# A change to a kernel

A Trainium2 kernel in Tile. Each change is traced through the code before it is run; then its result is given, and at the end why.

## The kernel

This version passes the check below.

~~~python
import math
from contextlib import ExitStack
import numpy as np
import concourse.bass as bass
import concourse.tile as tile
from concourse import mybir
from concourse.masks import make_identity
from concourse._compat import with_exitstack
F32 = mybir.dt.float32
BF16 = mybir.dt.bfloat16
U32 = mybir.dt.uint32
AF = mybir.ActivationFunctionType
ALU = mybir.AluOpType
AX = mybir.AxisListType
PSUM = bass.MemoryType.PSUM
P = 128
BANK = 512
LN_EPS = 1e-5
TINY = 1e-15
MAXNORM = float(np.float32(1.0 - 1e-3))
ZMAX = float(np.float32(1.0 - 1e-5))
NEG_LN_UMIN = -math.log(1.0 - ZMAX * ZMAX)
DIST_MIN = 1e-13
SERIES_BELOW = 0.04
def spans(start, stop, step):
    return [(a, min(a + step, stop)) for a in range(start, stop, step)]
@with_exitstack
def gnn_stack(ctx: ExitStack, tc: tile.TileContext, t, out: bass.AP):
    nc = tc.nc
    N, D = t["x"].shape
    assert D == P
    NT = -(-N // P)
    NFULL = N // P
    rows = [min(P, N - i * P) for i in range(NT)]
    adj, adjT = t["adj"], t["adjT"]
    const = ctx.enter_context(tc.tile_pool(name="const", bufs=1))
    keep = ctx.enter_context(tc.tile_pool(name="keep", bufs=1))
    ident = const.tile([P, P], F32, name="ident")
    make_identity(nc, ident)
    def weight(name, k0=0):
        w = const.tile([P, D], F32, name=f"w_{name}_{k0}")
        nc.sync.dma_start(out=w, in_=t[name][k0:k0 + P, :])
        return w
    def column(name):
        c = const.tile([P, 1], F32, name=f"col_{name}")
        nc.sync.dma_start(out=c, in_=t[name].rearrange("(p o) -> p o", o=1))
        return c
    def across(name):
        n = t[name].shape[0]
        r = const.tile([P, n], F32, name=f"row_{name}")
        nc.gpsimd.dma_start(out=r, in_=t[name].partition_broadcast(P))
        return r
    x = keep.tile([P, NT, D], F32, name="x")
    nc.vector.memset(x[:, NT - 1, :], 0.0)
    if NFULL:
        nc.sync.dma_start(out=x[:, :NFULL, :], in_=t["x"][:NFULL * P, :].rearrange("(n p) d -> p n d", p=P))
    if NFULL < NT:
        nc.sync.dma_start(out=x[:rows[-1], NT - 1, :], in_=t["x"][NFULL * P:, :])
    def wide(v, n=D):
        return v[:, :, None].to_broadcast([v.shape[0], v.shape[1], n])
    def over_tiles(r, n=NT, p=P):
        return r[:p, None, :].to_broadcast([p, n, r.shape[1]])
    def groups():
        g = [(a, b, P) for a, b in spans(0, NFULL, BANK // D)]
        if NFULL < NT:
            g.append((NFULL, NT, rows[-1]))
        return g
    class Values:
        def __init__(self, pool, tag):
            self.pool, self.tag, self.n = pool, tag, 0
        def new(self, like=None):
            self.n += 1
            shape = [P, NT] if like is None else list(like.shape)
            return self.pool.tile(shape, F32, name=f"{self.tag}{self.n}")
        def tt(self, a, b, op):
            o = self.new(a)
            nc.vector.tensor_tensor(o, a, b, op=op)
            return o
        def mul(self, a, b):
            return self.tt(a, b, ALU.mult)
        def add(self, a, b):
            return self.tt(a, b, ALU.add)
        def ts(self, a, s1, op0, s2=None, op1=ALU.bypass):
            o = self.new(a)
            nc.vector.tensor_scalar(o, a, s1, s2, op0=op0, op1=op1)
            return o
        def act(self, a, func, **kw):
            o = self.new(a)
            nc.scalar.activation(o, a, func, **kw)
            return o
        def recip(self, a):
            o = self.new(a)
            nc.vector.reciprocal(o, a)
            return o
        def sqrt(self, a):
            s = self.act(a, AF.Sqrt)
            q = self.mul(a, self.recip(s))
            return self.ts(self.add(s, q), 0.5, ALU.mult)
        def norm(self, sq):
            return self.sqrt(self.ts(sq, TINY * TINY, ALU.max))
        def shrink(self, n):
            return self.ts(self.recip(self.ts(n, TINY, ALU.max)), MAXNORM, ALU.mult, 1.0, ALU.min)
        def artanh_over(self, z):
            zc = self.ts(z, ZMAX, ALU.min)
            q = self.recip(self.ts(zc, -1.0, ALU.mult, 1.0, ALU.add))
            q = self.mul(self.ts(zc, 1.0, ALU.add), q)
            a = self.ts(self.act(q, AF.Ln), 0.5, ALU.mult)
            f = self.mul(a, self.recip(z))
            s = self.mul(z, z)
            p = self.ts(s, 1.0 / 9.0, ALU.mult, 1.0 / 7.0, ALU.add)
            for c in (1.0 / 5.0, 1.0 / 3.0, 1.0):
                p = self.ts(self.mul(p, s), c, ALU.add)
            m = self.ts(s, SERIES_BELOW, ALU.is_lt)
            nc.vector.copy_predicated(f, m.bitcast(U32), p)
            return f
        def rowsum(self, src):
            o = self.new()
            nc.vector.tensor_reduce(o, src, AX.X, ALU.add)
            return o
    def scaled(dst, src, v):
        nc.vector.tensor_tensor(dst, src, wide(v), op=ALU.mult)
    def layernorm(dst, src, tmp, V):
        mu = V.ts(V.rowsum(src), 1.0 / D, ALU.mult)
        nc.vector.tensor_tensor(dst, src, wide(mu), op=ALU.subtract)
        nc.scalar.activation(tmp, dst, AF.Square)
        sd = V.sqrt(V.ts(V.rowsum(tmp), 1.0 / D, ALU.mult, LN_EPS, ALU.add))
        scaled(dst, dst, V.recip(sd))
    def affine(dst, g, b):
        nc.vector.tensor_tensor(dst, dst, over_tiles(g), op=ALU.mult)
        nc.vector.tensor_tensor(dst, dst, over_tiles(b), op=ALU.add)
    def transposed(dst, src, psum):
        for n, (a, b, r) in enumerate(groups()):
            ps = psum.tile([P, BANK], F32, name="ps")
            for i in range(a, b):
                nc.tensor.transpose(ps[:, (i - a) * P:(i - a) * P + r], src[:r, i, :], ident[:r, :r])
            w = (b - a - 1) * P + r
            (nc.scalar.copy if n % 2 else nc.vector.tensor_copy)(dst[:, a * P:a * P + w], ps[:, :w])
    def linear_T(dst, w, src, psum, bias=None):
        for a, b in spans(0, N, BANK):
            ps = psum.tile([P, BANK], F32, name="ps")
            nc.tensor.matmul(ps[:, :b - a], w, src[:, a:b], start=True, stop=True)
            if bias is None:
                nc.vector.tensor_copy(dst[:, a:b], ps[:, :b - a])
            else:
                nc.scalar.activation(dst[:, a:b], ps[:, :b - a], AF.Identity, bias=bias)
    def linear_rows(dst, terms, psum, bias=None):
        nc.vector.memset(dst[:, NT - 1, :], 0.0)
        for a, b, r in groups():
            ps = psum.tile([P, BANK // D, D], F32, name="ps")
            for i in range(a, b):
                for k, (src, w) in enumerate(terms):
                    nc.tensor.matmul(ps[:r, i - a, :], src[:, i * P:i * P + r], w,
                                     start=k == 0, stop=k == len(terms) - 1)
            if bias is None:
                nc.vector.tensor_copy(dst[:r, a:b, :], ps[:r, :b - a, :])
            else:
                nc.vector.tensor_tensor(dst[:r, a:b, :], ps[:r, :b - a, :], over_tiles(bias, b - a, r), op=ALU.add)
    with ExitStack() as l0:
        wp = l0.enter_context(tc.tile_pool(name="l0", bufs=1))
        aggT = wp.tile([P, N], F32, name="aggT")
        xT = wp.tile([P, N], F32, name="xT")
        msg_s, msg_d = weight("L0_msg_wT", 0), weight("L0_msg_wT", P)
        upd_x, upd_a = weight("L0_upd_wT", 0), weight("L0_upd_wT", P)
        msg_b = column("L0_gnn_msg_b")
        upd_b, ln_w, ln_b = across("L0_gnn_upd_b"), across("L0_gnn_ln_w"), across("L0_gnn_ln_b")
        with ExitStack() as msg:
            mp = msg.enter_context(tc.tile_pool(name="msg", bufs=1))
            ap_ = msg.enter_context(tc.tile_pool(name="adjrows", bufs=2))
            gp = msg.enter_context(tc.tile_pool(name="gelu", bufs=3))
            psum = msg.enter_context(tc.tile_pool(name="ps_l0", bufs=2, space=PSUM))
            pbc = msg.enter_context(tc.tile_pool(name="ps_bc", bufs=2, space=PSUM))
            RG = 32
            sel = mp.tile([3 * RG, RG], BF16, name="sel")
            nc.vector.tensor_add(sel, ident[:3 * RG, 0:RG], ident[:3 * RG, RG:2 * RG])
            nc.vector.tensor_add(sel, sel, ident[:3 * RG, 2 * RG:3 * RG])
            sT = mp.tile([P, N], F32, name="sT")
            dT = mp.tile([P, N], F32, name="dT")
            transposed(xT, x, psum)
            linear_T(sT, msg_s, xT, psum, bias=msg_b)
            linear_T(dT, msg_d, xT, psum)
            HALF = -(-N // 2)
            halves = spans(0, N, HALF)
            part = mp.tile([P, N, len(halves)], F32, name="part")
            for g0 in range(0, N, RG):
                r0 = min(g0, N - RG)
                a = ap_.tile([3 * RG, N], F32, name="a")
                for k in range(3):
                    nc.sync.dma_start(out=a[k * RG:(k + 1) * RG, :], in_=adj[r0:r0 + RG, :])
                s = ap_.tile([3 * RG, N], BF16, name="s")
                nc.gpsimd.tensor_copy(s, a)
                for n in (2 * RG, RG):
                    nc.gpsimd.tensor_tensor(a[:n, :], a[:n, :], s[:n, :], op=ALU.subtract)
                    nc.gpsimd.tensor_copy(s[:n, :], a[:n, :])
                for i in range(g0, min(g0 + RG, N)):
                    one = sel[:, i - r0:i - r0 + 1].to_broadcast([3 * RG, P])
                    g = gp.tile([P, N], F32, name="g")
                    nc.scalar.activation(g, dT, AF.Gelu, bias=sT[:, i:i + 1])
                    for h, (b0, b1) in enumerate(halves):
                        bc = pbc.tile([P, HALF], F32, name="bc")
                        for c0, c1 in spans(b0, b1, BANK):
                            nc.tensor.matmul(bc[:, c0 - b0:c1 - b0], one, s[:, c0:c1], start=True, stop=True)
                        nc.vector.scalar_tensor_tensor(
                            g[:, b0:b1], g[:, b0:b1], 1.0, bc[:, :b1 - b0], op0=ALU.mult, op1=ALU.mult,
                            accum_out=part[:, i, h:h + 1])
            nc.vector.tensor_add(aggT, part[:, :, 0], part[:, :, 1])
        with ExitStack() as upd:
            rp = upd.enter_context(tc.tile_pool(name="upd", bufs=1))
            psum = upd.enter_context(tc.tile_pool(name="ps_upd", bufs=4, space=PSUM))
            V = Values(rp, "v0_")
            h = rp.tile([P, NT, D], F32, name="h")
            tmp = rp.tile([P, NT, D], F32, name="tmp")
            linear_rows(h, [(xT, upd_x), (aggT, upd_a)], psum, bias=upd_b)
            nc.scalar.activation(h, h, AF.Gelu)
            nc.vector.tensor_add(h, h, x)
            layernorm(h, h, tmp, V)
            affine(h, ln_w, ln_b)
            nc.vector.tensor_add(x, x, h)
            layernorm(x, x, tmp, V)
    with ExitStack() as l1:
        wp = l1.enter_context(tc.tile_pool(name="l1", bufs=1))
        stream = l1.enter_context(tc.tile_pool(name="adj1", bufs=3))
        xT = wp.tile([P, N], F32, name="xT")
        qT = wp.tile([P, N], F32, name="qT")
        kT = wp.tile([P, N], F32, name="kT")
        aggT = wp.tile([P, N], F32, name="aggT")
        mrow = wp.tile([P, NT, D], F32, name="mrow")
        w_msg, w_q, w_k = weight("L1_gnn_W_msg"), weight("L1_gnn_W_q"), weight("L1_gnn_W_k")
        upd_x, upd_a = weight("L1_gnn_W_upd", 0), weight("L1_gnn_W_upd", P)
        msg_bc, msg_br = column("L1_gnn_b_msg"), across("L1_gnn_b_msg")
        gate_b = across("L1_gnn_gate_bias")
        upd_b, gamma, beta = across("L1_gnn_b_upd"), across("L1_gnn_ln_gamma"), across("L1_gnn_ln_beta")
        with ExitStack() as pre:
            pp = pre.enter_context(tc.tile_pool(name="pre1", bufs=1))
            psum = pre.enter_context(tc.tile_pool(name="ps_pre1", bufs=4, space=PSUM))
            mT = pp.tile([P, N], F32, name="mT")
            transposed(xT, x, psum)
            linear_T(mT, w_msg, xT, psum, bias=msg_bc)
            linear_T(qT, w_q, mT, psum)
            linear_T(kT, w_k, mT, psum)
            linear_rows(mrow, [(xT, w_msg)], psum, bias=msg_br)
        with ExitStack() as att:
            gp = att.enter_context(tc.tile_pool(name="gates", bufs=2))
            pacc = att.enter_context(tc.tile_pool(name="ps_agg1", bufs=1, space=PSUM))
            plog = att.enter_context(tc.tile_pool(name="ps_log", bufs=2, space=PSUM))
            acc = pacc.tile([P, N], F32, name="acc")
            for j, r in enumerate(rows):
                at = stream.tile([P, N], F32, name="at")
                nc.sync.dma_start(out=at[:r, :], in_=adjT[j * P:j * P + r, :])
                w = gp.tile([P, N], F32, name="w")
                for a, b in spans(0, N, BANK):
                    lg = plog.tile([P, BANK], F32, name="lg")
                    nc.tensor.matmul(lg[:r, :b - a], kT[:, j * P:j * P + r], qT[:, a:b], start=True, stop=True)
                    nc.scalar.activation(w[:r, a:b], lg[:r, :b - a], AF.Sigmoid, bias=gate_b[:r, :],
                                         scale=1.0 / math.sqrt(D))
                nc.vector.tensor_mul(w[:r, :], w[:r, :], at[:r, :])
                nc.vector.tensor_mul(w[:r, :], w[:r, :], at[:r, :])
                for a, b in spans(0, N, BANK):
                    nc.tensor.matmul(acc[:, a:b], mrow[:r, j, :], w[:r, a:b], start=j == 0, stop=j == NT - 1)
            for a, b in spans(0, N, BANK):
                nc.vector.tensor_copy(aggT[:, a:b], acc[:, a:b])
        with ExitStack() as upd:
            rp = upd.enter_context(tc.tile_pool(name="upd1", bufs=1))
            psum = upd.enter_context(tc.tile_pool(name="ps_upd1", bufs=4, space=PSUM))
            V = Values(rp, "v1_")
            h = rp.tile([P, NT, D], F32, name="h")
            tmp = rp.tile([P, NT, D], F32, name="tmp")
            linear_rows(h, [(xT, upd_x), (aggT, upd_a)], psum, bias=upd_b)
            nc.vector.tensor_relu(h, h)
            layernorm(h, h, tmp, V)
            affine(h, gamma, beta)
            nc.vector.tensor_add(x, x, h)
            layernorm(x, x, tmp, V)
    with ExitStack() as l2:
        wp = l2.enter_context(tc.tile_pool(name="l2", bufs=1))
        V = Values(wp, "v2_")
        h = wp.tile([P, NT, D], F32, name="h")
        w_T, bias = weight("L2_WT"), across("L2_gnn_b")
        att_l, att_r, att_b = across("L2_gnn_att_wl"), across("L2_gnn_att_wr"), across("L2_gnn_att_b")
        def mobius_add(dst, a, y, sumv, aa, yy, tmp):
            nc.vector.tensor_tensor(sumv, a, y, op=ALU.add)
            nc.scalar.activation(tmp, sumv, AF.Square)
            ss = V.rowsum(tmp)
            ba = V.ts(aa, -1.0, ALU.mult, 1.0, ALU.add)
            by = V.ts(yy, -1.0, ALU.mult, 1.0, ALU.add)
            den = V.add(ss, V.mul(ba, by))
            rden = V.recip(V.ts(den, TINY, ALU.max))
            scaled(tmp, a, V.mul(ss, rden))
            scaled(dst, sumv, V.mul(ba, rden))
            nc.vector.tensor_add(dst, dst, tmp)
        with ExitStack() as pre:
            pp = pre.enter_context(tc.tile_pool(name="pre2", bufs=1))
            psum = pre.enter_context(tc.tile_pool(name="ps_pre2", bufs=4, space=PSUM))
            xT = pp.tile([P, N], F32, name="xT")
            u = pp.tile([P, NT, D], F32, name="u")
            tmp = pp.tile([P, NT, D], F32, name="tmp")
            sv = pp.tile([P, NT, D], F32, name="sv")
            yb = pp.tile([P, NT, D], F32, name="yb")
            def squares(src):
                nc.scalar.activation(tmp, src, AF.Square)
                return V.rowsum(tmp)
            transposed(xT, x, psum)
            n0 = V.norm(squares(x))
            s0 = V.shrink(n0)
            xn = V.ts(V.mul(n0, s0), TINY, ALU.max)
            linear_rows(u, [(xT, w_T)], psum)
            scaled(u, u, s0)
            q = squares(u)
            mxn = V.norm(q)
            th = V.act(V.mul(mxn, V.artanh_over(xn)), AF.Tanh)
            k1 = V.mul(V.mul(th, V.recip(mxn)), V.shrink(th))
            scaled(u, u, k1)
            uu = V.mul(q, V.mul(k1, k1))
            bsq = pp.tile([P, D], F32, name="bsq")
            nc.scalar.activation(bsq, bias, AF.Square)
            bs = V.new(bias[:, 0:1])
            nc.vector.tensor_reduce(bs, bsq, AX.X, ALU.add)
            bn = V.norm(bs)
            bth = V.act(bn, AF.Tanh)
            bk = V.mul(V.mul(bth, V.recip(bn)), V.shrink(bth))
            by = pp.tile([P, D], F32, name="by")
            nc.vector.tensor_scalar(by, bias, bk, None, op0=ALU.mult)
            nc.vector.tensor_copy(yb, over_tiles(by))
            mobius_add(h, u, yb, sv, uu, squares(yb), tmp)
            scaled(h, h, V.shrink(V.norm(squares(h))))
            x2 = squares(h)
            bv = V.ts(x2, -1.0, ALU.mult, 1.0, ALU.add)
            lnb = V.act(bv, AF.Ln)
            f = V.artanh_over(V.norm(x2))
            score = []
            for w in (att_l, att_r):
                nc.vector.tensor_tensor(tmp, h, over_tiles(w), op=ALU.mult)
                score.append(V.mul(f, V.rowsum(tmp)))
            sl = V.ts(score[0], att_b, ALU.add)
            sr = score[1]
        VT = wp.tile([P, N], F32, name="VT")
        MT = wp.tile([2, N], F32, name="MT")
        with ExitStack() as att:
            ap2 = att.enter_context(tc.tile_pool(name="pairs1", bufs=1))
            hT = ap2.tile([P, N], F32, name="hT")
            bB = ap2.tile([P, N], F32, name="bB")
            lnB = ap2.tile([P, N], F32, name="lnB")
            slB = ap2.tile([P, N], F32, name="slB")
            aux = [ap2.tile([2, N], F32, name=f"aux{k}") for k in range(2)]
            xz = ap2.tile([P, NT, 2], F32, name="xz")
            oz = ap2.tile([P, 2], F32, name="oz")
            nc.vector.memset(xz, 0.0)
            nc.vector.tensor_copy(xz[:, :, 0], x2)
            nc.vector.memset(oz[:, 0:1], 0.0)
            nc.vector.memset(oz[:, 1:2], 1.0)
            with tc.tile_pool(name="ps_tr2", bufs=4, space=PSUM) as psum:
                transposed(hT, h, psum)
                pair = [ap2.tile([P, NT, 2], F32, name=f"pair{k}") for k in range(2)]
                for k in range(2):
                    nc.vector.memset(pair[k], 1.0)
                    nc.vector.tensor_scalar(pair[k][:, :, k], x2, -0.5, None, op0=ALU.mult)
                jobs = [(dst, P, lambda i, r, v=v: v[:r, i:i + 1].to_broadcast([r, P]))
                        for dst, v in ((bB, bv), (lnB, lnb), (slB, sl))]
                jobs += [(aux[k], 2, lambda i, r, k=k: pair[k][:r, i, :]) for k in range(2)]
                for dst, m, src in jobs:
                    for n, (a, b, r) in enumerate(groups()):
                        ps = psum.tile([P, BANK], F32, name="ps")
                        for i in range(a, b):
                            nc.tensor.transpose(ps[:m, (i - a) * P:(i - a) * P + r], src(i, r), ident[:r, :r])
                        w = (b - a - 1) * P + r
                        (nc.scalar.copy if n % 2 else nc.vector.tensor_copy)(dst[:, a * P:a * P + w], ps[:m, :w])
            CW = -(-N // 3)
            ep = att.enter_context(tc.tile_pool(name="pairs", bufs=2))
            stream = att.enter_context(tc.tile_pool(name="adj2", bufs=3))
            pacc = att.enter_context(tc.tile_pool(name="ps_acc2", bufs=1, space=PSUM))
            pg = att.enter_context(tc.tile_pool(name="ps_g", bufs=2, space=PSUM))
            for c0, c1 in spans(0, N, CW):
                cw = c1 - c0
                accV = pacc.tile([P, CW], F32, name="accV")
                accM = pacc.tile([2, CW], F32, name="accM")
                for j, r in enumerate(rows):
                    j0 = j * P
                    at = stream.tile([P, CW], F32, name="at")[:r, :cw]
                    nc.sync.dma_start(out=at, in_=adjT[j0:j0 + r, c0:c1])
                    gram = pg.tile([P, CW], F32, name="gram")
                    for a, b in spans(0, cw, BANK):
                        nc.tensor.matmul(gram[:r, a:b], hT[:, j0:j0 + r], hT[:, c0 + a:c0 + b], start=True, stop=False)
                        nc.tensor.matmul(gram[:r, a:b], aux[0][:, j0:j0 + r], aux[1][:, c0 + a:c0 + b],
                                         start=False, stop=True)
                    def work(name):
                        return ep.tile([P, CW], F32, name=name)[:r, :cw]
                    dist, den, tq, y, e, v, s2, p = (
                        work(n) for n in ("dist", "den", "tq", "y", "e", "v", "s2", "p"))
                    nc.vector.tensor_scalar(dist, gram[:r, :cw], -2.0, DIST_MIN, op0=ALU.mult, op1=ALU.max)
                    nc.vector.scalar_tensor_tensor(den, bB[:r, c0:c1], bv[:r, j:j + 1], dist,
                                                   op0=ALU.mult, op1=ALU.add)
                    nc.gpsimd.tensor_mul(tq, dist, den)
                    nc.scalar.activation(y, tq, AF.Ln)
                    nc.scalar.activation(y, y, AF.Exp, scale=-0.5)
                    nc.scalar.activation(e, y, AF.Square)
                    nc.vector.tensor_mul(e, e, tq)
                    nc.vector.scalar_tensor_tensor(y, e, 3.0, y, op0=ALU.subtract, op1=ALU.mult)
                    nc.vector.scalar_tensor_tensor(dist, dist, -1.0, y, op0=ALU.mult, op1=ALU.mult)
                    nc.scalar.activation(s2, dist, AF.Square, scale=0.5)
                    nc.vector.tensor_scalar(e, dist, 2.0 * ZMAX, None, op0=ALU.min)
                    nc.scalar.activation(e, e, AF.Ln, bias=1.0, scale=0.5)
                    nc.scalar.activation(v, den, AF.Ln)
                    nc.vector.scalar_tensor_tensor(v, v, lnb[:r, j:j + 1], lnB[:r, c0:c1],
                                                   op0=ALU.subtract, op1=ALU.subtract)
                    nc.gpsimd.tensor_scalar(v, v, NEG_LN_UMIN, 0.0, op0=ALU.min, op1=ALU.max)
                    nc.vector.scalar_tensor_tensor(v, e, 2.0, v, op0=ALU.mult, op1=ALU.add)
                    nc.gpsimd.tensor_scalar(p, s2, 1.0 / 9.0, 1.0 / 7.0, op0=ALU.mult, op1=ALU.add)
                    nc.gpsimd.tensor_mul(p, p, s2)
                    nc.vector.scalar_tensor_tensor(p, p, 1.0 / 5.0, s2, op0=ALU.add, op1=ALU.mult)
                    nc.vector.scalar_tensor_tensor(p, p, 1.0 / 3.0, s2, op0=ALU.add, op1=ALU.mult)
                    nc.vector.scalar_tensor_tensor(p, p, 1.0, dist, op0=ALU.add, op1=ALU.mult)
                    nc.gpsimd.tensor_scalar(s2, s2, SERIES_BELOW, None, op0=ALU.is_lt)
                    nc.vector.copy_predicated(v, s2.bitcast(U32), p)
                    wt = tq
                    nc.scalar.activation(wt, slB[:r, c0:c1], AF.Sigmoid, bias=sr[:r, j:j + 1])
                    nc.gpsimd.tensor_mul(wt, wt, at)
                    nc.gpsimd.tensor_mul(wt, wt, y)
                    nc.vector.tensor_mul(wt, wt, v)
                    nc.vector.tensor_mul(den, den, wt)
                    for a, b in spans(0, cw, BANK):
                        nc.tensor.matmul(accV[:, a:b], h[:r, j, :], wt[:, a:b], start=j == 0, stop=j == NT - 1)
                        nc.tensor.matmul(accM[:, a:b], xz[:r, j, :], wt[:, a:b], start=j == 0, stop=False)
                        nc.tensor.matmul(accM[:, a:b], oz[:r, :], den[:, a:b], start=False, stop=j == NT - 1)
                for a, b in spans(0, cw, BANK):
                    nc.vector.tensor_copy(VT[:, c0 + a:c0 + b], accV[:, a:b])
                    nc.scalar.copy(MT[:, c0 + a:c0 + b], accM[:, a:b])
        with ExitStack() as fin:
            fp = fin.enter_context(tc.tile_pool(name="fin2", bufs=1))
            psum = fin.enter_context(tc.tile_pool(name="ps_fin2", bufs=3, space=PSUM))
            pm = fin.enter_context(tc.tile_pool(name="ps_m2", bufs=1, space=PSUM))
            u = fp.tile([P, NT, D], F32, name="u")
            tmp = fp.tile([P, NT, D], F32, name="tmp")
            sv = fp.tile([P, NT, D], F32, name="sv")
            nc.vector.memset(u[:, NT - 1, :], 0.0)
            sums = fp.tile([P, NT, 2], F32, name="sums")
            nc.vector.memset(sums, 0.0)
            ms = pm.tile([P, NT, 2], F32, name="ms")
            for a, b, r in groups():
                ps = psum.tile([P, BANK // D, D], F32, name="ps")
                for i in range(a, b):
                    nc.tensor.transpose(ps[:r, i - a, :], VT[:, i * P:i * P + r], ident)
                    nc.tensor.transpose(ms[:r, i, :], MT[:, i * P:i * P + r], ident[:2, :2])
                nc.vector.tensor_copy(u[:r, a:b, :], ps[:r, :b - a, :])
            for a, b, r in groups():
                nc.vector.tensor_copy(sums[:r, a:b, :], ms[:r, a:b, :])
            def squares(src):
                nc.scalar.activation(tmp, src, AF.Square)
                return V.rowsum(tmp)
            bX = V.mul(bv, sums[:, :, 0])
            kh = V.mul(V.ts(bv, 0.25, ALU.mult), V.add(bX, sums[:, :, 1]))
            kv = V.ts(V.mul(bv, bv), -0.25, ALU.mult)
            scaled(u, u, kv)
            scaled(tmp, h, kh)
            nc.vector.tensor_add(u, u, tmp)
            uu = squares(u)
            un = V.norm(uu)
            th = V.act(V.mul(un, V.recip(V.ts(bv, TINY, ALU.max))), AF.Tanh)
            k3 = V.mul(th, V.recip(un))
            scaled(u, u, k3)
            mobius_add(u, h, u, sv, x2, V.mul(uu, V.mul(k3, k3)), tmp)
            n = V.norm(squares(u))
            s = V.shrink(n)
            n = V.ts(V.mul(n, s), TINY, ALU.max)
            scaled(u, u, V.mul(s, V.artanh_over(n)))
            nc.vector.tensor_relu(u, u)
            n = V.norm(squares(u))
            th = V.act(n, AF.Tanh)
            scaled(u, u, V.mul(V.mul(th, V.recip(n)), V.shrink(th)))
            nc.vector.tensor_add(x, x, u)
            layernorm(x, x, tmp, V)
    with ExitStack() as l3:
        wp = l3.enter_context(tc.tile_pool(name="l3", bufs=1))
        held = l3.enter_context(tc.tile_pool(name="adj3", bufs=1))
        stream = l3.enter_context(tc.tile_pool(name="adj3s", bufs=2))
        pacc = l3.enter_context(tc.tile_pool(name="ps_acc3", bufs=1, space=PSUM))
        psum = l3.enter_context(tc.tile_pool(name="ps_l3", bufs=2, space=PSUM))
        w3, b3 = weight("L3_gnn_W"), across("L3_gnn_b")
        V = Values(wp, "v3_")
        nT = wp.tile([P, N], F32, name="nT")
        x1 = wp.tile([P, NT, D], F32, name="x1")
        tmp = wp.tile([P, NT, D], F32, name="tmp")
        HELD = min(NT, 10)
        kept = {}
        def neighbours(src, order):
            acc = pacc.tile([P, N], F32, name="acc")
            for n, j in enumerate(order):
                r = rows[j]
                if j in kept:
                    at = kept[j]
                else:
                    if j >= NT - HELD:
                        at = kept[j] = held.tile([P, N], F32, name=f"held{j}")
                    else:
                        at = stream.tile([P, N], F32, name="at")
                    nc.sync.dma_start(out=at[:r, :], in_=adjT[j * P:j * P + r, :])
                for a, b in spans(0, N, BANK):
                    nc.tensor.matmul(acc[:, a:b], src[:r, j, :], at[:r, a:b], start=n == 0, stop=n == NT - 1)
            for k, (a, b) in enumerate(spans(0, N, BANK)):
                (nc.scalar.copy if k % 2 else nc.vector.tensor_copy)(nT[:, a:b], acc[:, a:b])
        def swish(dst):
            linear_rows(dst, [(nT, w3)], psum, bias=b3)
            nc.scalar.activation(tmp, dst, AF.Sigmoid)
            nc.vector.tensor_mul(dst, dst, tmp)
        neighbours(x, range(NT))
        swish(x1)
        neighbours(x1, range(NT - 1, -1, -1))
        swish(x1)
        nc.vector.tensor_add(x, x, x1)
        layernorm(x, x, tmp, V)
        if NFULL:
            nc.sync.dma_start(out=out[:NFULL * P, :].rearrange("(n p) d -> p n d", p=P), in_=x[:, :NFULL, :])
        if NFULL < NT:
            nc.sync.dma_start(out=out[NFULL * P:, :], in_=x[:rows[-1], NT - 1, :])
_TRANSPOSED = {
    "adjT": "adj",
    "L0_msg_wT": "L0_gnn_msg_w",
    "L0_upd_wT": "L0_gnn_upd_w",
    "L2_WT": "L2_gnn_W",
}
_REPLACED = ("L0_gnn_msg_w", "L0_gnn_upd_w", "L2_gnn_W")
def kernel(**inputs):
    import concourse.bacc as bacc
    from concourse.bass_utils import run_bass_kernel_spmd
    laid = {k: np.ascontiguousarray(v) for k, v in inputs.items() if k not in _REPLACED}
    laid |= {k: np.ascontiguousarray(np.asarray(inputs[v]).T) for k, v in _TRANSPOSED.items()}
    nc = bacc.Bacc("TRN2", target_bir_lowering=False, num_devices=1)
    arrays, args = {}, {}
    for name, a in laid.items():
        arrays[f"in_{name}"] = a
        args[name] = nc.dram_tensor(f"in_{name}", a.shape, mybir.dt.from_np(a.dtype), kind="ExternalInput").ap()
    out = nc.dram_tensor("out_0", laid["x"].shape, F32, kind="ExternalOutput").ap()
    with tile.TileContext(nc) as tc:
        gnn_stack(tc, args, out)
    r = run_bass_kernel_spmd(nc, [arrays], core_ids=[0])
    return r.results[0]["out_0"]
~~~

## The check

Each version is built for the chip and then run in the instruction-level simulator with its race detector on. The run must end, and the outputs must be finite and agree with the reference within bounds. A version can fail by a data race, a semaphore race, a deadlock, NaN or inf, wrong values, a read of memory that it has not written, or a refusal by the build. The simulator fills memory that was never written with NaN and refuses most reads of bytes that still belong to an earlier tile. Tile gives a tile its slot at its first write; tiles of one tag take their slots in the order in which the code first writes them, while other ready work may be reordered; a deadlock over slots is found when the kernel is built.

## Change 1, to the kernel above

~~~diff
--- before.py
+++ after.py
@@ -155,24 +155,312 @@
                 nc.vector.tensor_copy(dst[:r, a:b, :], ps[:r, :b - a, :])
             else:
                 nc.vector.tensor_tensor(dst[:r, a:b, :], ps[:r, :b - a, :], over_tiles(bias, b - a, r), op=ALU.add)
+    NB = 24
+    JB = -(-N // NB)
+    NFB = N // JB
+    CAP, RG = 4, P // 4
+    NC = P // RG
+    OV = 24
+    EDGE = float(P)
     with ExitStack() as l0:
         wp = l0.enter_context(tc.tile_pool(name="l0", bufs=1))
         aggT = wp.tile([P, N], F32, name="aggT")
-        xT = wp.tile([P, N], F32, name="xT")
         msg_s, msg_d = weight("L0_msg_wT", 0), weight("L0_msg_wT", P)
         upd_x, upd_a = weight("L0_upd_wT", 0), weight("L0_upd_wT", P)
-        msg_b = column("L0_gnn_msg_b")
+        msg_b, msg_br = column("L0_gnn_msg_b"), across("L0_gnn_msg_b")
         upd_b, ln_w, ln_b = across("L0_gnn_upd_b"), across("L0_gnn_ln_w"), across("L0_gnn_ln_b")
+        bad_n = wp.tile([1, 1], mybir.dt.int32, name="bad_n")
         with ExitStack() as msg:
             mp = msg.enter_context(tc.tile_pool(name="msg", bufs=1))
+            dram = msg.enter_context(tc.tile_pool(name="tables", bufs=1, space=bass.MemoryType.DRAM))
+            d_tab = dram.tile([NB * JB, D], F32, name="d_tab")
+            s_tab = dram.tile([NT * P, D], F32, name="s_tab")
+            s3_tab = dram.tile([NT, 3, RG, NC, D], BF16, name="s3_tab")
+            tri = mp.tile([JB, JB + 1], BF16, name="tri")
+            trif = mp.tile([JB, JB + 1], F32, name="trif")
+            nc.vector.memset(trif, 1.0)
+            nc.gpsimd.affine_select(
+                out=trif[:, :JB], in_=trif[:, :JB], compare_op=ALU.is_gt, fill=0.0, base=0,
+                pattern=[[1, JB]], channel_multiplier=-1)
+            nc.vector.scalar_tensor_tensor(
+                trif[:, :JB], ident[:JB, :JB], EDGE, trif[:, :JB], op0=ALU.mult, op1=ALU.add)
+            nc.vector.tensor_copy(tri, trif)
+            same = mp.tile([3 * RG, CAP, RG], BF16, name="same")
+            for q in range(3):
+                eye = ident[q * RG:(q + 1) * RG, q * RG:(q + 1) * RG]
+                nc.vector.tensor_copy(same[q * RG:(q + 1) * RG, :, :],
+                                      eye[:, None, :].to_broadcast([RG, CAP, RG]))
+            own = mp.tile([P, RG], F32, name="own")
+            nc.vector.tensor_add(own, ident[:, 0:RG], ident[:, RG:2 * RG])
+            nc.vector.tensor_add(own, own, ident[:, 2 * RG:3 * RG])
+            nc.vector.tensor_add(own, own, ident[:, 3 * RG:4 * RG])
+            d3 = [mp.tile([JB, NB, D], BF16, name=f"d3_{q}") for q in range(3)]
+            bad = mp.tile([P, NT], F32, name="bad")
+            with ExitStack() as pre:
+                pp = pre.enter_context(tc.tile_pool(name="pre0", bufs=1))
+                psum = pre.enter_context(tc.tile_pool(name="ps_pre0", bufs=4, space=PSUM))
+                xT = pp.tile([P, N], F32, name="xT")
+                s = pp.tile([P, NT, D], F32, name="s")
+                d = pp.tile([JB, NB, D], F32, name="d")
+                transposed(xT, x, psum)
+                linear_rows(s, [(xT, msg_s)], psum, bias=msg_br)
+                nc.vector.memset(d[:, NB - 1, :], 0.0)
+                blocks = [(a, b, JB) for a, b in spans(0, NFB, BANK // D)]
+                if NFB < NB:
+                    blocks.append((NFB, NB, N - NFB * JB))
+                for n, (a, b, r) in enumerate(blocks):
+                    ps = psum.tile([P, BANK // D, D], F32, name="ps")
+                    for i in range(a, b):
+                        nc.tensor.matmul(ps[:r, i - a, :], xT[:, i * JB:i * JB + r], msg_d, start=True, stop=True)
+                    (nc.scalar.copy if n % 2 else nc.vector.tensor_copy)(d[:r, a:b, :], ps[:r, :b - a, :])
+                nc.sync.dma_start(out=d_tab.rearrange("(b p) d -> p b d", p=JB), in_=d)
+                nc.sync.dma_start(out=s_tab.rearrange("(n p) d -> p n d", p=P), in_=s)
+                s_q = [pp.tile([P, NT, D], BF16, name=f"s_q{q}") for q in range(3)]
+                for v, parts in ((d, d3), (s, s_q)):
+                    for q, part in enumerate(parts):
+                        nc.scalar.copy(part, v)
+                        if q < 2:
+                            nc.vector.tensor_tensor(v, v, part, op=ALU.subtract)
+                for q in range(3):
+                    for c in range(NC):
+                        nc.sync.dma_start(out=s3_tab[:, q, :, c, :].rearrange("t i d -> i t d"),
+                                          in_=s_q[q][c * RG:(c + 1) * RG, :, :])
+            HB = NB // 3
+            PB = BANK // P
+            lp = msg.enter_context(tc.tile_pool(name="load", bufs=2))
+            ap_ = msg.enter_context(tc.tile_pool(name="rowsof", bufs=4))
+            mk = msg.enter_context(tc.tile_pool(name="masks", bufs=3))
+            sl_ = msg.enter_context(tc.tile_pool(name="third", bufs=4))
+            sp = msg.enter_context(tc.tile_pool(name="rest", bufs=1))
+            gp = msg.enter_context(tc.tile_pool(name="fetch", bufs=5))
+            vp = msg.enter_context(tc.tile_pool(name="values", bufs=3))
+            ep = msg.enter_context(tc.tile_pool(name="slots", bufs=6))
+            wp_ = msg.enter_context(tc.tile_pool(name="weights", bufs=3))
+            p_misc = msg.enter_context(tc.tile_pool(name="ps_misc", bufs=2, space=PSUM))
+            p_slot = msg.enter_context(tc.tile_pool(name="ps_slot", bufs=3, space=PSUM))
+            p_wt = msg.enter_context(tc.tile_pool(name="ps_wt", bufs=2, space=PSUM))
+            p_out = msg.enter_context(tc.tile_pool(name="ps_out", bufs=1, space=PSUM))
+            class Rows:
+                def __init__(self, t):
+                    self.t, self.r0, self.r = t, t * P, rows[t]
+                    third = range(NB // HB)
+                    self.at, self.mask, self.rk, self.S = ([None for _ in third] for _ in range(4))
+                    self.rem, self.parts, self.ps = {}, {}, {}
+                    self.ar, self.far, self.ix = {}, {}, {}
+                def when(self):
+                    base = (self.t - 1) * NB
+                    yield base - HB - 2, self.load_s
+                    for h in range(NB // HB):
+                        b = base + h * HB
+                        yield b - 2 * HB + 3, lambda h=h: self.load(h)
+                        yield b, lambda h=h: self.find(h)
+                        yield b + 1, lambda h=h: self.rank(h)
+                        yield b + 2, lambda h=h: self.keep_rank(h)
+                        for k in range(CAP):
+                            yield b + 3 + k // 2, lambda h=h, k=k: self.slot(h, k)
+                        yield b + 3, lambda h=h: self.last_part(h)
+                        for n in range(2):
+                            m = 2 * h + n
+                            yield b - 4 + 3 * n, lambda m=m: self.load_row(m)
+                            yield b + 4 + 2 * n, lambda m=m: self.rank_row(m)
+                            yield b + 5 + 2 * n, lambda m=m: self.past(m)
+                            yield b + 6 + 2 * n, lambda m=m: self.largest_of(m)
+                    b = base + NB + 1
+                    yield b, self.largest
+                    for n in range(OV // 8):
+                        yield b - 1 + n * 6, lambda n=n: self.start_far(n)
+                        yield b + 1 + n, lambda n=n: self.where(n)
+                        yield b + 1 + n * 6, lambda n=n: self.fetch(n)
+                    yield b + 6, self.check
+                    b = base + 2 * NB + 6
+                    for n in range(OV // 8):
+                        yield b + n * 5, lambda n=n: self.far_gelu(n)
+                        for k in range(0, 8, 2):
+                            yield b + n * 5 + 1 + k // 2, lambda n=n, k=k: self.far_sum(n, k, k + 2)
+                    yield b + 5 * (OV // 8) + 1, self.turn
+                    yield b + 5 * (OV // 8) + 2, self.close
+                def load_s(self):
+                    self.s3 = vp.tile([3 * RG, NC, D], BF16, name="s3")
+                    nc.sync.dma_start(out=self.s3, in_=s3_tab[self.t].rearrange("q i c d -> (q i) c d"))
+                def load(self, h):
+                    r0, r = self.r0, self.r
+                    a = self.at[h] = lp.tile([JB, HB, P], F32, name="at")
+                    b0, b1 = h * HB, min((h + 1) * HB, NFB)
+                    if r < P:
+                        nc.vector.memset(a, 0.0)
+                    elif b1 < (h + 1) * HB:
+                        nc.vector.memset(a[:, HB - 1, :], 0.0)
+                    nc.sync.dma_start(
+                        out=a[:, :b1 - b0, :r],
+                        in_=adjT[b0 * JB:b1 * JB, r0:r0 + r].rearrange("(b p) i -> p b i", p=JB))
+                    if b1 < (h + 1) * HB:
+                        nc.sync.dma_start(out=a[:N - NFB * JB, HB - 1, :r], in_=adjT[NFB * JB:, r0:r0 + r])
+                def find(self, h):
+                    a = self.at[h]
+                    self.mask[h] = mk.tile([JB, HB, P], BF16, name="mask")
+                    nc.vector.tensor_scalar(self.mask[h], a, 0.0, None, op0=ALU.not_equal)
+                    self.parts[h] = [sl_.tile([JB, HB, P], BF16, name=f"part{q}") for q in range(3)]
+                    nc.scalar.copy(self.parts[h][0], a)
+                def rank(self, h):
+                    self.ps[h] = []
+                    for c in range(0, HB, PB):
+                        ps = p_misc.tile([P, PB, P], F32, name="ps")
+                        nc.tensor.matmul(ps[:JB], tri[:, :JB], self.mask[h][:, c:c + PB, :], start=True, stop=True)
+                        self.ps[h].append(ps)
+                    rem = self.rem[h] = lp.tile([JB, HB, P], F32, name="rem")
+                    nc.vector.tensor_tensor(rem, self.at[h], self.parts[h][0], op=ALU.subtract)
+                def keep_rank(self, h):
+                    rk = self.rk[h] = sp.tile([JB, HB, P], BF16, name="rk")
+                    for n, ps in enumerate(self.ps[h]):
+                        nc.scalar.copy(rk[:, n * PB:(n + 1) * PB, :], ps[:JB])
+                    nc.scalar.copy(self.parts[h][1], self.rem[h])
+                def slot(self, h, k):
+                    if k == 0:
+                        self.S[h] = sl_.tile([JB, HB, NC, CAP, RG], BF16, name="S")
+                    nc.vector.tensor_scalar(
+                        self.S[h][:, :, :, k, :], self.rk[h].rearrange("p b (c i) -> p b c i", c=NC), EDGE + k, None,
+                        op0=ALU.is_equal)
+                def last_part(self, h):
+                    nc.vector.tensor_tensor(self.parts[h][2], self.rem[h], self.parts[h][1], op=ALU.subtract)
+                def load_row(self, m):
+                    n_in = min((m + 1) * PB * JB, N) - m * PB * JB
+                    ar = self.ar[m] = ap_.tile([P, PB, JB], F32, name="ar")
+                    if self.r < P or n_in < PB * JB:
+                        nc.vector.memset(ar, 0.0)
+                    nc.sync.dma_start(out=ar.rearrange("p b j -> p (b j)")[:self.r, :n_in],
+                                      in_=adj[self.r0:self.r0 + self.r, m * PB * JB:m * PB * JB + n_in])
+                def rank_row(self, m):
+                    ps = self.ps[m, "row"] = p_misc.tile([P, PB, P], F32, name="ps")
+                    for b in range(m * PB, (m + 1) * PB):
+                        nc.tensor.matmul(ps[:, b % PB, :JB + 1], self.mask[b // HB][:, b % HB, :], tri,
+                                         start=True, stop=True)
+                def past(self, m):
+                    if m == 0:
+                        self.o = sp.tile([P, NB, JB], F32, name="o")
+                        self.cand = vp.tile([P, NB, 8], F32, name="cand")
+                        self.count = vp.tile([P, NB], F32, name="count")
+                    ps, b = self.ps[m, "row"], slice(m * PB, (m + 1) * PB)
+                    nc.vector.scalar_tensor_tensor(self.o[:, b, :], ps[:, :, :JB], EDGE + CAP, self.ar[m],
+                                                   op0=ALU.is_ge, op1=ALU.mult)
+                    nc.vector.tensor_scalar(self.count[:, b], ps[:, :, JB], -float(CAP), 0.0,
+                                            op0=ALU.add, op1=ALU.max)
+                def largest_of(self, m):
+                    for b in range(m * PB, (m + 1) * PB):
+                        nc.vector.max(self.cand[:, b, :], self.o[:, b, :])
+                def largest(self):
+                    c = self.cand.rearrange("p g e -> p (g e)")
+                    self.v = vp.tile([P, OV], F32, name="v")
+                    for e in range(0, OV, 8):
+                        nc.vector.max(self.v[:, e:e + 8], c)
+                        if e + 8 < OV:
+                            nc.vector.match_replace(c, self.v[:, e:e + 8], c, 0.0)
+                def check(self):
+                    some = vp.tile([P, OV], F32, name="some")
+                    twin = vp.tile([P, OV], F32, name="twin")
+                    n = vp.tile([P, 3], F32, name="n")
+                    nc.vector.tensor_scalar(some, self.v, 0.0, None, op0=ALU.is_gt)
+                    nc.vector.tensor_tensor(twin[:, 1:], self.v[:, 1:], self.v[:, :OV - 1], op=ALU.is_equal)
+                    nc.vector.tensor_tensor(twin[:, 1:], twin[:, 1:], some[:, 1:], op=ALU.mult)
+                    nc.vector.tensor_reduce(n[:, 0:1], some, AX.X, ALU.add)
+                    nc.vector.tensor_reduce(n[:, 1:2], twin[:, 1:], AX.X, ALU.add)
+                    nc.vector.tensor_reduce(n[:, 2:3], self.count, AX.X, ALU.add)
+                    nc.vector.tensor_tensor(n[:, 2:3], n[:, 2:3], n[:, 0:1], op=ALU.subtract)
+                    nc.vector.tensor_tensor(bad[:, self.t:self.t + 1], n[:, 2:3], n[:, 1:2], op=ALU.add)
+                def start_far(self, n):
+                    g = self.far[n] = gp.tile([P, 8, D], F32, name="far")
+                    nc.sync.dma_start(
+                        out=g, in_=s_tab[self.r0:self.r0 + P, :][:, None, :].to_broadcast([P, 8, D]))
+                def where(self, n):
+                    ix = self.ix[n] = gp.tile([P, 8], U32, name="ix")
+                    nc.vector.max_index(ix, self.v[:, n * 8:n * 8 + 8], self.o.rearrange("p b j -> p (b j)"))
+                def fetch(self, n):
+                    for k in range(8):
+                        nc.gpsimd.indirect_dma_start(
+                            out=self.far[n][:, k, :], out_offset=None, in_=d_tab[:, :],
+                            in_offset=bass.IndirectOffsetOnAxis(ap=self.ix[n][:, k:k + 1], axis=0),
+                            compute_op=ALU.add)
+                def far_gelu(self, n):
+                    nc.scalar.activation(self.far[n], self.far[n], AF.Gelu)
+                def far_sum(self, n, k0, k1):
+                    for k in range(k0, k1):
+                        w = self.v[:, n * 8 + k:n * 8 + k + 1]
+                        nc.vector.scalar_tensor_tensor(
+                            self.agg, self.far[n][:, k, :], w, self.agg, op0=ALU.mult, op1=ALU.add)
+                def turn(self):
+                    self.ps_t = p_misc.tile([P, PB, P], F32, name="ps")
+                    nc.tensor.transpose(self.ps_t[:, 0, :], self.agg, ident)
+                def close(self):
+                    nc.scalar.copy(aggT[:, self.r0:self.r0 + self.r], self.ps_t[:, 0, :self.r])
+                def pick(self, b):
+                    h, n = divmod(b, HB)
+                    sl = p_slot.tile([P, NC, D], F32, name="sl")
+                    nc.tensor.matmul(sl, same, self.s3, start=True, stop=False)
+                    if b % 2 == 0:
+                        self.wt = p_wt.tile([P, 2, NC, RG], F32, name="wt")
+                    for c in range(NC):
+                        S = self.S[h][:, n, c, :, :]
+                        for q in range(3):
+                            nc.tensor.matmul(sl[:, c, :], S, d3[q][:, b, :], start=False,
+                                             stop=c == NC - 1 and q == 2)
+                        for q in range(3):
+                            nc.tensor.matmul(self.wt[:, b % 2, c, :], S, self.parts[h][q][:, n, c * RG:(c + 1) * RG],
+                                             start=q == 0, stop=q == 2)
+                    return sl
+                def add_up(self, b, g, W):
+                    if b == 0:
+                        self.acc = p_out.tile([P, D], F32, name="acc")
+                    for c in range(NC):
+                        nc.tensor.matmul(self.acc[c * RG:(c + 1) * RG, :], W[:, b % 2, c, :], g[:, c, :],
+                                         start=b == 0, stop=b == NB - 1)
+                    if b == NB - 1:
+                        self.agg = vp.tile([P, D], F32, name="agg")
+                        nc.scalar.copy(self.agg, self.acc)
+            LAG = 3
+            R = [Rows(i) for i in range(NT)]
+            steps = sorted(((g, n, step) for n, (g, step) in enumerate(x for v in R for x in v.when())),
+                           key=lambda x: x[:2])
+            with tc.manual_schedule():
+                late = []
+                for block in range(NT * NB):
+                    i, b = divmod(block, NB)
+                    if b % 2 == 0:
+                        W = wp_.tile([P, 2, NC, RG], F32, name="W")
+                    while steps and steps[0][0] < block:
+                        steps.pop(0)[2]()
+                    sl = R[i].pick(b)
+                    while steps and steps[0][0] == block:
+                        steps.pop(0)[2]()
+                    g = ep.tile([P, NC, D], F32, name="g")
+                    nc.scalar.activation(g, sl, AF.Gelu)
+                    if b % 2:
+                        nc.vector.tensor_tensor(
+                            W, R[i].wt, own[:, None, None, :].to_broadcast([P, 2, NC, RG]), op=ALU.mult)
+                    late.append((R[i], b, g, W))
+                    if len(late) > LAG:
+                        v, *job = late.pop(0)
+                        v.add_up(*job)
+                for v, *job in late:
+                    v.add_up(*job)
+                for _, _, step in steps:
+                    step()
+            most = vp.tile([P, 1], F32, name="most")
+            ones = vp.tile([P, 1], F32, name="ones")
+            nc.vector.memset(ones, 1.0)
+            nc.vector.tensor_reduce(most, bad, AX.X, ALU.add)
+            ps = p_misc.tile([P, BANK // P, P], F32, name="ps")
+            nc.tensor.matmul(ps[:1, 0, :1], ones, most, start=True, stop=True)
+            nc.vector.tensor_copy(bad_n, ps[:1, 0, :1])
+        n_bad = nc.values_load(bad_n[0:1, 0:1])
+        with tc.If(n_bad > 0), ExitStack() as msg:
+            mp = msg.enter_context(tc.tile_pool(name="all", bufs=1))
             ap_ = msg.enter_context(tc.tile_pool(name="adjrows", bufs=2))
             gp = msg.enter_context(tc.tile_pool(name="gelu", bufs=3))
             psum = msg.enter_context(tc.tile_pool(name="ps_l0", bufs=2, space=PSUM))
             pbc = msg.enter_context(tc.tile_pool(name="ps_bc", bufs=2, space=PSUM))
-            RG = 32
             sel = mp.tile([3 * RG, RG], BF16, name="sel")
             nc.vector.tensor_add(sel, ident[:3 * RG, 0:RG], ident[:3 * RG, RG:2 * RG])
             nc.vector.tensor_add(sel, sel, ident[:3 * RG, 2 * RG:3 * RG])
+            xT = mp.tile([P, N], F32, name="xT")
             sT = mp.tile([P, N], F32, name="sT")
             dT = mp.tile([P, N], F32, name="dT")
             transposed(xT, x, psum)
@@ -203,6 +491,9 @@
                             g[:, b0:b1], g[:, b0:b1], 1.0, bc[:, :b1 - b0], op0=ALU.mult, op1=ALU.mult,
                             accum_out=part[:, i, h:h + 1])
             nc.vector.tensor_add(aggT, part[:, :, 0], part[:, :, 1])
+        xT = l0.enter_context(tc.tile_pool(name="l0x", bufs=1)).tile([P, N], F32, name="xT")
+        with tc.tile_pool(name="ps_xT", bufs=4, space=PSUM) as psum:
+            transposed(xT, x, psum)
         with ExitStack() as upd:
             rp = upd.enter_context(tc.tile_pool(name="upd", bufs=1))
             psum = upd.enter_context(tc.tile_pool(name="ps_upd", bufs=4, space=PSUM))
~~~

### Trace

1. The diff, in order.
 - Constants: NB=24, JB=ceil(N/24), NFB=N//JB, CAP=4, RG=32, NC=4, OV=24, EDGE=128.
 - xT leaves pool `l0`; `msg_br` and `bad_n` are added.
 - DRAM tiles `d_tab`, `s_tab`, `s3_tab`; SBUF tiles `tri`, `same`, `own`, `d3`, `bad`; a `pre0` phase that fills the DRAM tiles and `d3`.
 - Nine SBUF pools and four PSUM pools (`ps_misc` 2, `ps_slot` 3, `ps_wt` 2, `ps_out` 1).
 - Class `Rows` with timed steps, run under `tc.manual_schedule()`.
 - A reduction to `bad_n`, `values_load`, and the old loop moved under `tc.If(n_bad > 0)`.
 - xT is rebuilt afterwards in pool `l0x`.

 N is not printed. N=2708 serves as a sample: NT=22, last rows 20, JB=113, NFB=23, tail 109.

2. Ranks. `tri` keeps 1 where j-p>0, and 128 is added on the diagonal, so a neighbour gets 128 + earlier neighbours, at most 240. That is exact in BF16. A non-neighbour gets at most 112, below 128. Column JB of `trif` keeps the memset 1.0, so it counts. `ps[:, b % PB, :JB + 1]` needs 114 of 128 columns.

3. Tables. `d[:, NB-1, :]` is zeroed before the 109-row tail; `linear_rows` zeroes the last tile of `s`. Hence `d_tab` (2712 rows) and `s_tab` are fully written. The DMAs read d and s before the in-place subtracts that split them, and Tile tracks that write after read. `s3_tab` is filled for q 0..2, c 0..3, then read as `(q i) c d`, 96 partitions. The layouts match.

4. The arithmetic of `pick`. Output partition is k*32+i. `same` puts s of row c*32+i there in three BF16 parts; S adds d of the k-th neighbour. `wt` is S against the weights, and `own` keeps column i. `add_up` sums into partitions c*32. A missing slot has zero weight and a finite gelu.

5. PSUM bits. `sl` is started once over its full 2 KiB by `same`; later matmuls have start=False and accumulate. `wt` runs groups one after another in one bank; a later first_mm clears bits but leaves data, as the Trainium skill's PSUM page says, and no finished group is added to again. `acc` is opened by four matmuls in four different quadrants, whose zero regions are separate by the same page. Eight banks are used in all, and `acc` stays alone in its own.

6. Can manual order write a slot whose old readers are still to be emitted? With base=(t-1)*24, time is counted from base.
 - at (2 slots): load h at 8h-13; the tile two back is last read at 8h-15.
 - part0 (4): written 8h, rewritten 8h+32; its last pick is block 8h+31. Steps equal to a block run after `pick`.
 - S (4): written 8h+3, rewritten 8h+35, last pick 8h+31.
 - ar (4): written -4, -1, 4, 7, then 12; the first is read at 5.
 - rk (1): 8h+2 against reads up to 8h+4.
 - far (5): 24, 30, 36, 48, 54, 60; the first ends at 58.
 - ix (5): 26..28, 50..52; fetches end at 38.

7. The tight one is `o`, one slot. `past` first writes it at 5; `where` reads at 26, 27, 28; the next tile's first write is at 29. One block apart, but in order.

8. `ps_misc`, two slots. `rank` takes both at 8h+1, `keep_rank` frees them at 8h+2; `rank_row` at 8h+4 and 8h+6 is drained at 8h+5 and 8h+7. `turn` falls at offset 16 and `close` at 17, where `rank` for h=2 also falls. Does `rank` go first? The sort key is (g, n), and the closing tile has the lower row index, so `close` precedes it. No cycle appears.

9. First and last trips. For t=0 every step with negative g runs in sorted order before `pick(0)`. `agg` of tile t is written at block (t+1)*24+2; `far_sum` begins at +7. The next `acc` opens at +3, after that copy. At the end `late` is flushed before the leftover steps, so the last agg exists. W is written on the odd block; `add_up` of the even one comes two blocks later, and three W slots cover that.

10. Unwritten bytes. For r=20, `a` is cleared entirely; for the tail block, `a[:, HB - 1, :]` is. `ar` is cleared when r<P or n_in=448<452. Column 0 of `twin` is never read. Every column of `bad` and all 24 blocks of `o` are written.

11. Overflow. `largest` takes 24 values from the per-block top eights. A block holding more than eight leftovers, or a row with more than 24, leaves count above `some`, so `bad` is positive. Equal neighbours in v raise it too. For zero entries `max_index` finds some zero of `o`, an index below 2712, and weight 0 cancels it. The flat index b*JB+j is the row of `d_tab`.

12. Accumulating gathers. `start_far` writes far by the sync queue, then eight `indirect_dma_start` calls from gpsimd add into disjoint `[:, k, :]`. The DMA page warns that an accumulate can lose a write to the same bytes; here each k has its own bytes, and Tile makes the add wait for the initial write. `far_gelu` reads the same tile, so it depends on all eight. The accumulate goes out on gpsimd, the allowed issuer.

13. Space at the sample. const about 12416, x 11264, l0 10880, then mp 19648, lp 16384, ap_ 7296, mk 6144, sl_ 57344, sp 12896, gp 20640, vp 8352, ep 12288, wp_ 3072: 198624 bytes, against about 212992. Over 13 KiB remain.

14. The fallback. Inside the If, xT, sT, dT and part are written before use, with `msg_b` still loaded; aggT is rewritten whole. With HALF=1354, three banks times two plus two is eight. xT is then rebuilt outside for `linear_rows`. Operands: only VectorE, ScalarE and TensorE touch PSUM; `scalar_tensor_tensor` in `past` has one PSUM input; `acc[96:128]` starts on a legal column tile.

15. Weighing. No step followed a suspicion to failure. The riskiest new access is the single-slot `o`, closed by `yield b + 1 + n, lambda n=n: self.where(n)` ending at 28 against the rewrite at 29. What stays open is builder acceptance. The forecast is that the check is passed.

Verdict before the run: it passes the check (chance of passing: 75 in 100).

### Result

The version passed the check. It also gave the right result on a Trainium2 chip.

## Why change 1 passed

A near version deadlocked:

~~~text
DeadlockException: Deadlock detected!
Tile o_730 (needed by I-733, InstTensorScalarPtr from kernel.py::342) is waiting for a slot of tag 'o' (without tag= or offset=, a tile's tag is its name) of pool 'rest' (bufs=1); all of that tag's slots are held by o_354.
Tile at_1038 (needed by I-1039, InstDMACopy from kernel.py::292) is waiting for a slot of tag 'at' (without tag= or offset=, a tile's tag is its name) of pool 'load' (bufs=2); all of that tag's slots are held by at_449, at_621.
If the tiles on a line above must be live at the same time, raise bufs= for their tag or give some of them another tag.
  line 820, in kernel: with tile.TileContext(nc) as tc:
~~~

From that version to this one:

~~~diff
--- before.py
+++ after.py
@@ -266,10 +266,11 @@
                             yield b + 5 + 2 * n, lambda m=m: self.past(m)
                             yield b + 6 + 2 * n, lambda m=m: self.largest_of(m)
-                    b = base + NB + 3
+                    b = base + NB + 1
                     yield b, self.largest
                     for n in range(OV // 8):
-                        yield b - 1 + n * 2, lambda n=n: self.start_far(n)
-                        yield b + 1 + n * 2, lambda n=n: self.fetch(n)
-                    yield b + 2 + 2 * (OV // 8), self.check
+                        yield b - 1 + n * 6, lambda n=n: self.start_far(n)
+                        yield b + 1 + n, lambda n=n: self.where(n)
+                        yield b + 1 + n * 6, lambda n=n: self.fetch(n)
+                    yield b + 6, self.check
                     b = base + 2 * NB + 6
                     for n in range(OV // 8):
@@ -370,11 +371,12 @@
                     nc.sync.dma_start(
                         out=g, in_=s_tab[self.r0:self.r0 + P, :][:, None, :].to_broadcast([P, 8, D]))
+                def where(self, n):
+                    ix = self.ix[n] = gp.tile([P, 8], U32, name="ix")
+                    nc.vector.max_index(ix, self.v[:, n * 8:n * 8 + 8], self.o.rearrange("p b j -> p (b j)"))
                 def fetch(self, n):
-                    ix = gp.tile([P, 8], U32, name="ix")
-                    nc.vector.max_index(ix, self.v[:, n * 8:n * 8 + 8], self.o.rearrange("p b j -> p (b j)"))
                     for k in range(8):
                         nc.gpsimd.indirect_dma_start(
                             out=self.far[n][:, k, :], out_offset=None, in_=d_tab[:, :],
-                            in_offset=bass.IndirectOffsetOnAxis(ap=ix[:, k:k + 1], axis=0),
+                            in_offset=bass.IndirectOffsetOnAxis(ap=self.ix[n][:, k:k + 1], axis=0),
                             compute_op=ALU.add)
                 def far_gelu(self, n):
~~~

The place most easily broken is `o`: pool `rest` has `bufs=1`, and under `tc.manual_schedule()` the step times fix the order. With offsets from `base`, which steps by `NB` = 24 per row tile, `past` first writes `o` at 5 and next at 29. Every read of the old `o` must therefore be issued before that write.

Here `b = base + NB + 1`, and `yield b + 1 + n, lambda n=n: self.where(n)` puts the three `max_index` reads at 26, 27 and 28. The gathers, at 26, 32 and 38, need only `ix` and `far`, which have five slots each.

The near version had `b = base + NB + 3`, and `fetch` itself ran `max_index` on `self.o` at `b + 1 + n * 2`: 28, 30, 32. Two reads of the old `o` stood behind the write at 29, which needed its slot. The message says this: `o_730` waits for tag 'o' of pool 'rest' (bufs=1), held by `o_354`. I-733 is likely the `scalar_tensor_tensor` in `past`. The `at_1038` line is likely a consequence: the steps that would free `at_449` and `at_621` stand behind the stuck write.

The rule, a slot is freed only after its tile's last access, comes from the message and the code's order. The near version gave no program, so nothing of it reached a chip. This version ran correctly on one.

The trace in hindsight. Step 7 decided it, and step 15 named the same line: reads end at 28, the rewrite is at 29. The near version's deadlock confirms that this was the real risk.

Step 8 is false in "`turn` falls at offset 16 and `close` at 17, where `rank` for h=2 also falls". The second `b` is `base + 2 * NB + 6`, so `turn` is at 54 + 16 = 70 and `close` at 71, which are 22 and 23 modulo 24. `turn` meets `rank_row(5)` at 22, not `rank`; those two take the two `ps` slots and both are drained at 23, before `rank` at 25. The conclusion of no cycle stands.

The result settles the doubt left in step 15 about builder acceptance.

To carry over. When steps under `tc.manual_schedule()` share a one-slot tile across row tiles, list the time of every read of the old tile, including one inside a later helper such as `fetch`, and compare it with the next tile's first write.
